# Carrier instruction after the Vector engine's waits: semaphore increment replaced by a small memset

A Trainium2 kernel in raw Bass, reviewed for correctness before it was run.

## The reference

~~~python
import numpy as np
import jax
import jax.numpy as jnp
def _softmax(x, axis=-1):
    return jax.nn.softmax(x, axis=axis)
def _gelu(x):
    return jax.nn.gelu(x, approximate=True)
def _silu(x):
    return jax.nn.silu(x)
def _sigmoid(x):
    return jax.nn.sigmoid(x)
def _layernorm(x, axis=-1, eps=1e-05):
    m = jnp.mean(x, axis=axis, keepdims=True)
    v = jnp.var(x, axis=axis, keepdims=True)
    return (x - m) / jnp.sqrt(v + eps)
def _scatter_add(tgt, idx, src, axis=0):
    return tgt.at[idx].add(src)
def _segment_sum(src, seg, n):
    return jax.ops.segment_sum(src, seg, n)
kernel_name = 'mk_adj_resnorm_d4_adj_r2_8c9fa1'
def setup_inputs(seed: int=0):
    np.random.seed(seed)
    _w = jnp.asarray
    def _rec_inputs():
        import jax
        import jax.numpy as jnp
        _gk = jax.random.key(seed)
        x = 7.22e-05 + 1 * jax.random.normal(jax.random.fold_in(_gk, 1), (16, 512, 256), jnp.float32)
        _a = jax.random.bernoulli(jax.random.fold_in(_gk, 2), 0.03125, (16, 512, 512))
        adj = _a.astype(jnp.int32)
        return (x, adj)
    x, adj = _rec_inputs()
    def _L0_gnn_setup():
        import jax, jax.numpy as jnp
        import numpy as np
        NEG_INF = -1000000000.0
        ALPHA = 0.1
        key = jax.random.key(seed)
        k1, k2, k3, k4, k5 = jax.random.split(key, 5)
        B, N, Din, Dout = (8, 1024, 256, 256)
        features = jax.random.normal(k1, (B, N, Din), dtype=jnp.float32)
        graph = jax.random.randint(k2, (B, N, N), 0, 2, dtype=jnp.int64)
        lim_w = 1.414 * np.sqrt(6.0 / (Din + Dout))
        w = jax.random.uniform(k3, (Din, Dout), jnp.float32, -lim_w, lim_w)
        lim_a = 1.414 * np.sqrt(6.0 / (Dout + 1))
        a1 = jax.random.uniform(k4, (Dout, 1), jnp.float32, -lim_a, lim_a)
        a2 = jax.random.uniform(k5, (Dout, 1), jnp.float32, -lim_a, lim_a)
        return {'features': features, 'graph': graph, 'w': w, 'a1': a1, 'a2': a2}
    _L0_gnn_all = _L0_gnn_setup()
    _L0_gnn_in = {k: v for k, v in _L0_gnn_all.items() if k in ('w', 'a1', 'a2')}
    del _L0_gnn_all
    def _L1_gnn_setup():
        import jax, jax.numpy as jnp
        import numpy as np
        L = 3
        D = 256
        B, N = (8, 512)
        EPS = 1e-05
        def layernorm(x, gamma, beta):
            mu = jnp.mean(x, axis=-1, keepdims=True)
            var = jnp.var(x, axis=-1, keepdims=True)
            return (x - mu) * jax.lax.rsqrt(var + EPS) * gamma + beta
        key = jax.random.key(seed)
        ks = jax.random.split(key, 12)
        s = 1.0 / np.sqrt(D)
        node_features = jax.random.normal(ks[0], (B, N, D), dtype=jnp.float32)
        adjacency_matrix = jax.random.randint(ks[1], (B, N, N), 0, 2, dtype=jnp.int32)
        return {'node_features': node_features, 'adjacency_matrix': adjacency_matrix, 'attn_w': jax.random.normal(ks[2], (L, 2 * D), dtype=jnp.float32) * (1.0 / np.sqrt(2 * D)), 'attn_b': jax.random.normal(ks[3], (L,), dtype=jnp.float32) * 0.01, 'W1': jax.random.normal(ks[4], (L, D, 4 * D), dtype=jnp.float32) * s, 'b1': jnp.zeros((L, 4 * D), dtype=jnp.float32), 'W2': jax.random.normal(ks[5], (L, 4 * D, D), dtype=jnp.float32) * (1.0 / np.sqrt(4 * D)), 'b2': jnp.zeros((L, D), dtype=jnp.float32), 'g1': jnp.ones((L, D), dtype=jnp.float32), 'beta1': jnp.zeros((L, D), dtype=jnp.float32), 'g2': jnp.ones((L, D), dtype=jnp.float32), 'beta2': jnp.zeros((L, D), dtype=jnp.float32)}
    _L1_gnn_all = _L1_gnn_setup()
    _L1_gnn_in = {k: v for k, v in _L1_gnn_all.items() if k in ('attn_w', 'attn_b', 'W1', 'b1', 'W2', 'b2', 'g1', 'beta1', 'g2', 'beta2')}
    del _L1_gnn_all
    def _L2_gnn_setup():
        import jax, jax.numpy as jnp
        import numpy as np
        ALPHA = 0.2
        K_NUM = 16
        NEG_INF = -9000000000000000.0
        key = jax.random.key(seed)
        k1, k2, k3, k4 = jax.random.split(key, 4)
        B, N, F_in, F_out = (4, 1024, 256, 256)
        h = jax.random.normal(k1, (B, N, F_in), dtype=jnp.float32)
        adj = jax.random.randint(k2, (B, N, N), 0, 2, dtype=jnp.int32)
        def xavier(k, shape, gain=1.414):
            fan_in, fan_out = (shape[0], shape[1])
            bound = gain * np.sqrt(6.0 / (fan_in + fan_out))
            return jax.random.uniform(k, shape, jnp.float32, -bound, bound)
        W = xavier(k3, (F_in, F_out))
        a = xavier(k4, (2 * F_out, 1))
        return {'h': h, 'adj': adj, 'W': W, 'a': a}
    _L2_gnn_all = _L2_gnn_setup()
    _L2_gnn_in = {k: v for k, v in _L2_gnn_all.items() if k in ('W', 'a')}
    del _L2_gnn_all
    def _L3_gnn_setup():
        import jax, jax.numpy as jnp
        import numpy as np
        B, N, D = (8, 512, 256)
        NH = 8
        DK = D // NH
        key = jax.random.key(seed)
        ks = jax.random.split(key, 6)
        x = jax.random.normal(ks[0], (B, N, D), dtype=jnp.float32)
        adj = jax.random.randint(ks[1], (B, N, N), 0, 2, dtype=jnp.int32)
        adj = jnp.maximum(adj, jnp.eye(N, dtype=jnp.int32)[None])
        s = 1.0 / np.sqrt(D)
        Wq = jax.random.normal(ks[2], (D, D), dtype=jnp.float32) * s
        Wk = jax.random.normal(ks[3], (D, D), dtype=jnp.float32) * s
        Wv = jax.random.normal(ks[4], (D, D), dtype=jnp.float32) * s
        Wo = jax.random.normal(ks[5], (D, D), dtype=jnp.float32) * s
        return {'x': x, 'adj': adj, 'Wq': Wq, 'Wk': Wk, 'Wv': Wv, 'Wo': Wo}
    _L3_gnn_all = _L3_gnn_setup()
    _L3_gnn_in = {k: v for k, v in _L3_gnn_all.items() if k in ('Wq', 'Wk', 'Wv', 'Wo')}
    del _L3_gnn_all
    return {'x': x, 'adj': adj, 'L0_gnn_w': _L0_gnn_in['w'], 'L0_gnn_a1': _L0_gnn_in['a1'], 'L0_gnn_a2': _L0_gnn_in['a2'], 'L1_gnn_attn_w': _L1_gnn_in['attn_w'], 'L1_gnn_attn_b': _L1_gnn_in['attn_b'], 'L1_gnn_W1': _L1_gnn_in['W1'], 'L1_gnn_b1': _L1_gnn_in['b1'], 'L1_gnn_W2': _L1_gnn_in['W2'], 'L1_gnn_b2': _L1_gnn_in['b2'], 'L1_gnn_g1': _L1_gnn_in['g1'], 'L1_gnn_beta1': _L1_gnn_in['beta1'], 'L1_gnn_g2': _L1_gnn_in['g2'], 'L1_gnn_beta2': _L1_gnn_in['beta2'], 'L2_gnn_W': _L2_gnn_in['W'], 'L2_gnn_a': _L2_gnn_in['a'], 'L3_gnn_Wq': _L3_gnn_in['Wq'], 'L3_gnn_Wk': _L3_gnn_in['Wk'], 'L3_gnn_Wv': _L3_gnn_in['Wv'], 'L3_gnn_Wo': _L3_gnn_in['Wo']}
def reference(x, adj, L0_gnn_w, L0_gnn_a1, L0_gnn_a2, L1_gnn_attn_w, L1_gnn_attn_b, L1_gnn_W1, L1_gnn_b1, L1_gnn_W2, L1_gnn_b2, L1_gnn_g1, L1_gnn_beta1, L1_gnn_g2, L1_gnn_beta2, L2_gnn_W, L2_gnn_a, L3_gnn_Wq, L3_gnn_Wk, L3_gnn_Wv, L3_gnn_Wo):
    import jax
    import jax.numpy as jnp
    def _L0_gnn_ref(features, graph, w, a1, a2):
        import jax, jax.numpy as jnp
        import numpy as np
        NEG_INF = -1000000000.0
        ALPHA = 0.1
        hidden = jnp.einsum('bni,io->bno', features, w)
        s1 = hidden @ a1
        s2 = hidden @ a2
        e = jax.nn.leaky_relu(s1 + jnp.swapaxes(s2, 1, 2), negative_slope=ALPHA)
        e = jnp.where(graph == 0, NEG_INF, e)
        attn = jax.nn.softmax(e, axis=-1)
        h_prime = jnp.einsum('bij,bjo->bio', attn, hidden)
        return jax.nn.elu(h_prime)
    def _L1_gnn_ref(node_features, adjacency_matrix, attn_w, attn_b, W1, b1, W2, b2, g1, beta1, g2, beta2):
        import jax, jax.numpy as jnp
        import numpy as np
        L = 3
        D = 256
        B, N = (8, 512)
        EPS = 1e-05
        def layernorm(x, gamma, beta):
            mu = jnp.mean(x, axis=-1, keepdims=True)
            var = jnp.var(x, axis=-1, keepdims=True)
            return (x - mu) * jax.lax.rsqrt(var + EPS) * gamma + beta
        n = adjacency_matrix.shape[-1]
        mask = adjacency_matrix.astype(jnp.float32) + jnp.eye(n, dtype=jnp.float32) > 0
        x = node_features
        d = x.shape[-1]
        for l in range(attn_w.shape[0]):
            si = x @ attn_w[l, :d]
            sj = x @ attn_w[l, d:]
            scores = si[:, :, None] + sj[:, None, :] + attn_b[l]
            scores = jnp.where(scores >= 0, scores, 0.2 * scores)
            scores = jnp.where(mask, scores, -jnp.inf)
            attn = jax.nn.softmax(scores, axis=-1)
            agg = jnp.einsum('bij,bjd->bid', attn, x)
            h = layernorm(x + agg, g1[l], beta1[l])
            ff = jax.nn.gelu(h @ W1[l] + b1[l], approximate=False) @ W2[l] + b2[l]
            x = layernorm(h + ff, g2[l], beta2[l])
        return x
    def _L2_gnn_ref(h, adj, W, a):
        import jax, jax.numpy as jnp
        import numpy as np
        ALPHA = 0.2
        K_NUM = 16
        NEG_INF = -9000000000000000.0
        F_out = W.shape[1]
        Wh = jnp.einsum('bnf,fo->bno', h, W)
        a1, a2 = (a[:F_out, 0], a[F_out:, 0])
        e_src = Wh @ a1
        e_dst = Wh @ a2
        e = e_src[:, :, None] + e_dst[:, None, :]
        e = jnp.where(e > 0, e, ALPHA * e)
        e = jnp.where(adj > 0, e, NEG_INF)
        attention = jax.nn.softmax(e, axis=2)
        topk_vals = jax.lax.top_k(attention, K_NUM)[0]
        kth = topk_vals[:, :, -1:]
        attention = jnp.where(attention < kth, 0.0, attention)
        h_prime = jnp.einsum('bij,bjo->bio', attention, Wh)
        return jax.nn.elu(h_prime)
    def _L3_gnn_ref(x, adj, Wq, Wk, Wv, Wo):
        import jax, jax.numpy as jnp
        import numpy as np
        B, N, D = (8, 512, 256)
        NH = 8
        DK = D // NH
        b, n, d = x.shape
        sqrt_dk = jnp.asarray(np.sqrt(DK), dtype=x.dtype)
        def heads(t):
            return t.reshape(b, n, NH, DK).transpose(0, 2, 1, 3)
        q = heads(x @ Wq)
        k = heads(x @ Wk)
        v = heads(x @ Wv)
        scores = jnp.einsum('bhnd,bhmd->bhnm', q, k) / sqrt_dk
        mask = adj.astype(bool)[:, None]
        scores = jnp.where(mask, scores, -jnp.inf)
        attn = jax.nn.softmax(scores, axis=-1)
        out = jnp.einsum('bhnm,bhmd->bhnd', attn, v)
        out = out.transpose(0, 2, 1, 3).reshape(b, n, d)
        return jax.nn.relu(out) @ Wo
    x = _layernorm(x + _L0_gnn_ref(x, adj, L0_gnn_w, L0_gnn_a1, L0_gnn_a2), axis=-1)
    x = _layernorm(x + _L1_gnn_ref(x, adj, L1_gnn_attn_w, L1_gnn_attn_b, L1_gnn_W1, L1_gnn_b1, L1_gnn_W2, L1_gnn_b2, L1_gnn_g1, L1_gnn_beta1, L1_gnn_g2, L1_gnn_beta2), axis=-1)
    x = _layernorm(x + _L2_gnn_ref(x, adj, L2_gnn_W, L2_gnn_a), axis=-1)
    x = _layernorm(x + _L3_gnn_ref(x, adj, L3_gnn_Wq, L3_gnn_Wk, L3_gnn_Wv, L3_gnn_Wo), axis=-1)
    return x
_drawn_inputs = setup_inputs
def setup_inputs(seed=0):
    import zlib
    import numpy as np
    out = dict(_drawn_inputs(seed))
    spreads = {'L1_gnn_b1': (0.0, 0.1),
     'L1_gnn_b2': (0.0, 0.1),
     'L1_gnn_g1': (1.0, 0.2),
     'L1_gnn_beta1': (0.0, 0.1),
     'L1_gnn_g2': (1.0, 0.2),
     'L1_gnn_beta2': (0.0, 0.1)}
    factors = {'L1_gnn_attn_b': 64.0}
    for name, (base, spread) in spreads.items():
        noise = np.random.default_rng([zlib.crc32(name.encode()), seed]).standard_normal(out[name].shape)
        drawn = base * np.exp(spread * noise) if base else spread * noise
        out[name] = jnp.asarray(drawn.astype(out[name].dtype))
    for name, factor in factors.items():
        out[name] = (out[name] * factor).astype(out[name].dtype)
    return out
~~~

## The kernel before

This version passed the check below.

Parts that the change does not touch are left out, as marked.

~~~python
from contextlib import ExitStack
import concourse.bass as bass
from concourse import mybir
F32 = mybir.dt.float32
BF16 = mybir.dt.bfloat16
F32R = mybir.dt.float32r
I32 = mybir.dt.int32
ALU = mybir.AluOpType
ACT = mybir.ActivationFunctionType
P = 128
MASKED = 1e30
LOWEST = -3e38
HIGHEST = 3e38
EPS = 1e-5
TOPK = 16
ALPHA = {"L0": 0.1, "L1.0": 0.2, "L1.1": 0.2, "L1.2": 0.2, "L2": 0.2}
SLOTS = 2
class Batch:
    def __init__(self, it, ahead):
        self.it, self.ahead = it, ahead
    def times(self, count, plus=0):
        return self.it * count + (self.ahead * count + plus)
# ... lines 23 to 37 left out
def build(nc, x, adj, w0, a01, a02, attn_w, attn_b, w1, b1, w2, b2, g1, beta1, g2, beta2,
          w2g, a2g, wq, wk, wv, wo, out):
    B, N, D = x.shape
    L, _, F = w1.shape
    NT = N // P
    DC = D // P
    FC = F // P
    FQ = FC // 4
    HN = N // 2
    HT = NT // 2
    NH = 8
    DK = D // NH
    HPC = P // DK
    DA = D + 2
    PAIRS = B // SLOTS
    L1K = [f"L1.{l}" for l in range(L)]
    GRAPH = ["L0", "L2"]
    ATT = ["L0"] + L1K + ["L2"]
    QUADS = [(m, half, i) for m in range(DC) for half in range(2) for i in range(HT)]
    NQ = len(QUADS)
    NK = HPC * NQ
    GROUPS = 2 * DC
    HALF = [
# ... lines 61 to 115 left out
    FILLERS = {("L3", "v1"): 12}
# ... lines 117 to 128 left out
    with ExitStack() as ctx:
        def sb(name, shape, dt=F32):
            return ctx.enter_context(nc.sbuf_tensor(name, shape, dt))
        def pair(name, shape, dt=F32):
            return [sb(f"{name}_{s}", shape, dt) for s in range(SLOTS)]
        def sem(name):
            return ctx.enter_context(nc.semaphore(name))
        def signal(name, events, first=0):
            return Events([sem(f"{name}_{s}") for s in range(SLOTS)], events, first)
        ident = sb("ident", [P, P])
        no_diag = sb("no_diag", [P, P], BF16)
        minus_half = sb("minus_half", [P, HT])
        w0_sb = sb("w0_sb", [P, DC, DA])
        wg_sb = sb("wg_sb", [P, DC, DA])
        aw_sb = sb("aw_sb", [P, DC, 2])
        awr_sb = sb("awr_sb", [P, L - 1, 2, D])
        ab_sb = sb("ab_sb", [P, L, NT, 2])
        w1_sb = sb("w1_sb", [P, L, DC, F])
        b1_sb = sb("b1_sb", [P, L, FC])
        w2_sb = sb("w2_sb", [P, L, FC, D])
        g1t_sb = sb("g1t_sb", [P, L, DC])
        beta1t_sb = sb("beta1t_sb", [P, L, DC])
        g1_sb = sb("g1_sb", [P, L, D])
        c1_sb = sb("c1_sb", [P, L, D])
        g2_sb = sb("g2_sb", [P, L, D])
        beta2_sb = sb("beta2_sb", [P, L, D])
        wq_sb = sb("wq_sb", [P, DC, D])
        wk_sb = sb("wk_sb", [P, DC, D])
        wv_sb = sb("wv_sb", [P, DC, D])
        wo_sb = sb("wo_sb", [P, DC, D])
        head_rows = sb("head_rows", [HPC, P])
        PT2 = sb("PT2", [P, HPC, NT, HN])
        gT = pair("gT", [P, FC, HN])
        HX = pair("HX", [P, NT, D])
        X = pair("X", [P, NT, D])
        X1 = pair("X1", [P, NT, D])
        R = pair("R", [P, NT, D])
        XT = pair("XT", [P, DC, N])
        V = pair("V", [P, NT, DA])
        T = pair("T", [P, NT, N])
        PT = pair("PT", [P, NT, N])
# ... lines 170 to 200 left out
        work = [[ctx.enter_context(nc.psum_tensor(f"work_{s}_{i}", [P, N], F32)) for i in range(2)]
                for s in range(SLOTS)]
        acc = [[ctx.enter_context(nc.psum_tensor(f"acc_{s}_{i}", [P, HT, D], F32)) for i in range(2)]
# ... lines 204 to 206 left out
        WEIGHTS = ["L0"] + L1K + ["L2"]
# ... lines 208 to 226 left out
        assert turn.per_batch % 2 == 0
        per_bank = turn.per_batch // 2
        filled = [[sem(f"filled_{s}_{i}") for i in range(2)] for s in range(SLOTS)]
        evacuated = [[sem(f"evacuated_{s}_{i}") for i in range(2)] for s in range(SLOTS)]
        acc_uses = [(k, 1) for k in ["L0"] + [k + c for k in L1K for c in ("", " ffn")] + ["L2"]] + [("scores 0", 1)]
        acc_uses = [list(acc_uses) for h in range(2)]
        for q in range(NQ):
            if q + 1 < NQ:
                for h in range(2):
                    acc_uses[h] += [(f"scores {q + 1}", 1)]
            if q % 2 == 0 and q:
                acc_uses[0] += [(f"outputs {q // 2 - 1}", 1)]
            if q + 1 == NQ:
                acc_uses[1] += [("rdenT 0", 1)]
            for h in range(2):
                acc_uses[h] += [(f"pT {q}", 1)]
        acc_uses[0] += [("rden 0", 1), ("L3", 1)]
        acc_uses[1] += [(f"outputs {GROUPS - 1}", 1), ("L3", 1)]
        acc_filled = [signal(f"acc_filled{h}", acc_uses[h]) for h in range(2)]
        acc_evacuated = [signal(f"acc_evacuated{h}", acc_uses[h], first=1) for h in range(2)]
        def place_of(q, r):
            return (r + 1) % HPC if q % 2 == 0 and q else r
        neg_max_ready = signal("neg_max_ready", [(k, NT) for k in ATT])
        summed = signal("summed", [(k, NT) for k in ATT])
        max_done = signal("max_done", [(k, NT) for k in ATT])
        neg_row_ready = signal("neg_row_ready", [("L2", NT)])
        edge_step = signal("edge_step", [("L0", 2)])
        topk_step = signal("topk_step", [("L2", 3 * NT)])
        lrelu_done = signal("lrelu_done", [(k, NT) for k in ATT])
        row_summed = signal("row_summed", [(k, 2 * NT) for k in L1K[1:]])
        scored = signal("scored", [(k, 2) for k in L1K[1:]])
        exp_done = signal("exp_done", [(k, NT) for k in ATT] + [("heads", NK)])
        kept = signal("kept", [("L2", NT)])
        rden_ready = signal("rden_ready", [(k, 2) for k in ATT] + [("m0", 1), ("m1", 1)])
        elu_done = signal("elu_done", [(k, 2) for k in GRAPH])
        norms = [("L0", 2)] + [(k + c, 2) for k in L1K for c in (" h", " x")][:-1]
        norms += [(L1K[-1] + " x", 1), ("L1", 1)] * 2 + [("L2", 2), ("L3", 2)]
        sum_ready = signal("sum_ready", norms)
        stats_ready = signal("stats_ready", norms)
        mean_ready = signal("mean_ready", norms)
        var_ready = signal("var_ready", norms)
        rstd_ready = signal("rstd_ready", norms)
        normed = signal("normed", norms)
        affines = [(k + c, 2) for k in L1K for c in (" h", " x")][:-1]
        affine_half = signal("affine_half", affines)
        affine_done = signal("affine_done", affines)
        first_normed = signal("first_normed", [("L3", 1)])
        x1_shifted = signal("x1_shifted", [("L1", 1)])
        def hold(eng, name="vector"):
            eng.sem_inc(held[name], 1)
        class Use:
            def __init__(self, s, it, key, n=0):
                i = turn.index(key, n)
                self.bank = work[s][i % 2]
                self.filled, self.evacuated = filled[s][i % 2], evacuated[s][i % 2]
                self.turn = it.times(per_bank, i // 2 + 1)
        class HeadUse:
            def __init__(self, s, it, place, name):
                if place < 2:
                    self.bank = flat(acc[s][place])
                    self.filled, self.filled_at = acc_filled[place].sems[s], acc_filled[place].value(it, name)
                    self.evacuated, self.done = acc_evacuated[place].sems[s], acc_evacuated[place].value(it, name)
                    self.free = acc_evacuated[place].value(it, name) - 1
                else:
                    u = Use(s, it, name, place - 2)
                    self.bank, self.filled, self.filled_at = u.bank[:], u.filled, u.turn
                    self.evacuated, self.free, self.done = u.evacuated, u.turn, u.turn + 1
        def target_score(s, key, t):
            return s12[s][:, t, 0:1] if key in L1K else V[s][:, t, D:D + 1]
        def tiles(half):
            return range(half * HT, (half + 1) * HT)
        def half_rows(half):
            return slice(half * HT, (half + 1) * HT)
        SOURCE = {"L0": HX, "L1.0": X1, "L1.1": X, "L1.2": X, "L2": X1, "L3": X1}
        MADE_BY = {"L1.0": "L0", "L2": "L1", "L3": "L2"}
        def walk(it, order, stages):
            for s, ahead, stage, key in order:
                if stage in stages:
                    stages[stage](s, Batch(it, ahead), key)
        def walk_opening(order, stages, wait_weights):
            left = list(WEIGHTS)
            for s, ahead, stage, key in order:
                if stage in stages:
                    while key in left:
                        wait_weights(left.pop(0))
                    stages[stage](s, Batch(0, ahead), key)
            for key in left:
                wait_weights(key)
        N_LOADS = {"L0": 3, "L2": 2 + 4} | {k: 2 + 5 + 4 for k in L1K}
        N_LOADS[L1K[0]] += 2 * DC
        N_CONSTS = 8
        N_FOLDED = {"L0": 2 * DC + 1, "L2": 2 * DC} | {L1K[0]: 4} | {k: 7 for k in L1K[1:]}
        block = ctx.enter_context(nc.Block())
        @block.sync
        def _(sp):
            n_loads = {k: 0 for k in WEIGHTS}
            def load(key, dst, src):
# ... lines 324 to 364 left out
            def load_next(s, it, key):
                if it.is_number(PAIRS - 1):
                    return
                sp.wait_ge(kept.sems[s], kept.value(it, "L2", NT - 1))
                hold(sp, "sync")
                load_x(s, it.next())
            def store(half):
                def stage(s, it, key):
                    sp.wait_ge(normed.sems[s], normed.value(it, "L3", half))
                    hold(sp, "sync")
                    there = out[it.times(SLOTS, s)].rearrange("(t p) d -> p t d", p=P)
                    sp.dma_start(there[:, half_rows(half), :], X[s][:, half_rows(half), :]).then_inc(sent.sems[s], 16)
# ... lines 377 to 386 left out
        def _(pool):
# ... lines 388 to 406 left out
            def wait_weights(key):
                pool.wait_ge(loaded[key], 16 * N_LOADS[key])
                hold(pool, "gpsimd")
                pool.wait_ge(folded[key], N_FOLDED[key])
                hold(pool, "gpsimd")
            def rsqrt(s, it, key, half):
                pool.wait_ge(var_ready.sems[s], var_ready.value(it, key, half))
# ... lines 414 to 443 left out
            def x_affine(half):
                def stage(s, it, key):
                    if key == L1K[-1]:
                        return
                    if key == L1K[0] and half == 0:
                        pool.wait_ge(sent.sems[s], it.times(32, 32))
                        hold(pool, "gpsimd")
                    pool.wait_ge(scored.sems[s], scored.value(it, L1K[L1K.index(key) + 1], half))
                    hold(pool, "gpsimd")
                    affine(s, it, key + " x", half, X[s], g2_sb, beta2_sb)
                    if key == L1K[0] and half == 1:
# ... lines 455 to 458 left out
            def load_next(s, it, key):
                if it.is_number(PAIRS - 1):
                    return
                pool.wait_ge(max_done.sems[s], max_done.value(it, L1K[-1], NT - 1))
                hold(pool, "gpsimd")
                load_adj(s, it.next())
            stages = {"load": load_next, "sum0": after_sum(0), "sum1": after_sum(1), "ha0": h_affine(0), "ha1": h_affine(1),
                      "xsum0": after_xsum(0), "xsum1": after_xsum(1), "xnorm0": after_x(0), "xnorm1": after_x(1), "xa0": x_affine(0), "xa1": x_affine(1),
                      "ysum0": after_sum(0), "ysum1": after_sum(1)}
            walk_opening(opening, stages, wait_weights)
            with pool.Fori(0, PAIRS - 1) as it:
                walk(it, to_a, stages)
                walk(it + 1, to_b, stages)
            walk(PAIRS - 1, closing, stages)
        @block.vector
        def _(dve):
            def fold_sources(w, a, first):
                for c in range(DC):
                    for half in range(2):
                        last = dve.tensor_tensor_reduce(PT2[:, 2 + half, first + c, :], w[:, c, 0:D], a[half], 1.0, 0.0,
                                                        ALU.mult, ALU.add, w[:, c, D + half:D + half + 1])
                        last.then_inc(folded["L0" if w is w0_sb else "L2"], 1)
            def wait_weights(key):
                dve.wait_ge(loaded[key], 16 * N_LOADS[key])
                hold(dve)
                if key == "L0":
                    fold_sources(w0_sb, [PT2[:, 0, half, 0:D] for half in range(2)], 0)
                    dve.wait_ge(folded[key], 2 * DC)
                    dve.tensor_scalar(w0_sb[:, :, D], w0_sb[:, :, D], -1.0, None, ALU.mult).then_inc(folded[key], 1)
                elif key == "L2":
                    fold_sources(wg_sb, [PT2[:, 0, 2 + half, :] for half in range(2)], DC)
                else:
                    l = L1K.index(key)
                    dve.tensor_tensor(c1_sb[:, l], c1_sb[:, l], PT2[:, 1, l, 0:D], ALU.add).then_inc(folded[key], 1)
                    bias = PT2[:, 1, 3, l:l + 1].broadcast_to([P, NT])
                    if l == 0:
                        dve.tensor_scalar(aw_sb[:, :, 0], aw_sb[:, :, 0], -1.0, None, ALU.mult).then_inc(folded[key], 1)
                        dve.memset(ab_sb[:, l], 0.0).then_inc(folded[key], 1)
                        dve.wait_ge(folded[key], 3)
                        dve.tensor_scalar(ab_sb[:, l, :, 0], bias, -1.0, None, ALU.mult).then_inc(folded[key], 1)
                    else:
                        row = awr_sb[:, l - 1]
                        shifts = PT2[:, 1, 3, 2 * P - 2 * l:2 * P - 2 * l + 2]
                        dve.tensor_scalar(row[:, 0], row[:, 0], -1.0, None, ALU.mult).then_inc(folded[key], 1)
                        dve.wait_ge(folded[key], 2)
                        hold(dve)
                        for k in range(2):
                            dve.tensor_tensor_reduce(PT2[:, 2 + k, l - 1, :], row[:, k], beta2_sb[:, l - 1], 1.0, 0.0, ALU.mult, ALU.add,
                                                     shifts[:, k:k + 1]).then_inc(folded[key], 1)
                        dve.wait_ge(folded[key], 4)
                        dve.tensor_tensor(row, row, g2_sb[:, l - 1:l].broadcast_to([P, 2, D]), ALU.mult).then_inc(folded[key], 1)
                        dve.tensor_tensor(ab_sb[:, l, :, 0], shifts[:, 0:1].broadcast_to([P, NT]), bias, ALU.subtract)\
                            .then_inc(folded[key], 1)
                        dve.tensor_copy(ab_sb[:, l, :, 1], shifts[:, 1:2].broadcast_to([P, NT])).then_inc(folded[key], 1)
                    dve.wait_ge(folded[key], N_FOLDED[key])
            dve.wait_ge(consts, N_CONSTS)
            for s in range(SLOTS):
                dve.memset(den[s][:], 0.0).then_inc(evacuated[s][0], 1)
                dve.memset(rden[s][:], 0.0).then_inc(evacuated[s][1], 1)
                dve.memset(edge_nan[s][:], 0.0).then_inc(acc_evacuated[0].sems[s], 1)
                dve.memset(has_edge[s][:], 0.0).then_inc(acc_evacuated[1].sems[s], 1)
            def make_masks(s, it, key):
                dve.wait_ge(adj_in.sems[s], adj_in.value(it, "L0", 15))
                dve.tensor_scalar(pos0[s][:], pos1[s][:], 0.0, MASKED, ALU.is_equal, ALU.mult).then_inc(masked.sems[s], 1)
                dve.wait_ge(masked.sems[s], masked.value(it, "L0", 0))
                dve.tensor_copy(pos1[s][:], pos0[s][:]).then_inc(masked.sems[s], 1)
                dve.wait_ge(masked.sems[s], masked.value(it, "L0", 1))
                for t in range(NT):
                    last = dve.tensor_tensor(pos1[s][:, t, t * P:(t + 1) * P], pos0[s][:, t, t * P:(t + 1) * P],
                                             no_diag[:], ALU.mult)
                last.then_inc(masked.sems[s], 1)
                dve.wait_ge(masked.sems[s], masked.value(it, "L0", 2))
            def x_transposed(half):
                def stage(s, it, key):
                    cols = slice(0, N) if half is None else slice(half * HN, (half + 1) * HN)
                    u = Use(s, it, f"xT {key}" if half is None else f"xT{half} {key}", 1)
                    dve.wait_ge(u.filled, u.turn)
                    there, here = XT[s][:, 1, cols], u.bank[:, 0:cols.stop - cols.start]
                    dve.tensor_copy(there, here).then_inc(u.evacuated, 1)
                return stage
            def scores_of_x(s, it, key):
                u = Use(s, it, f"s {key}")
                dve.wait_ge(u.filled, u.turn)
                dve.tensor_tensor(s12[s][:], u.bank[:, 0:NT * 2].rearrange("p (t k) -> p t k", k=2),
                                  ab_sb[:, L1K.index(key)], ALU.add).then_inc(u.evacuated, 1)
            def scores_of_rows(half):
                def stage(s, it, key):
                    l = L1K.index(key)
                    dve.wait_ge(normed.sems[s], normed.value(it, L1K[l - 1] + " x", half))
                    hold(dve)
                    for t in tiles(half):
                        for k in range(2):
                            dve.tensor_tensor_reduce(T[s][:, t, k * D:(k + 1) * D], HX[s][:, t, :], awr_sb[:, l - 1, k], 1.0,
                                                     0.0, ALU.mult, ALU.add, row_sums(s)[:, t, k:k + 1])\
                                .then_inc(row_summed.sems[s], 1)
                    dve.wait_ge(row_summed.sems[s], row_summed.value(it, key, (half + 1) * 2 * HT - 1))
                    at = half_rows(half)
                    dve.tensor_tensor(s12[s][:, at, :], row_sums(s)[:, at, :], ab_sb[:, l, at, :], ALU.add)\
                        .then_inc(scored.sems[s], 1)
                return stage
            def leaky_relu(half):
                def stage(s, it, key):
                    pos = pos1 if key in L1K else pos0
                    for t in tiles(half):
                        dve.wait_ge(summed.sems[s], summed.value(it, key, t))
                        hold(dve)
                        if key == "L2":
                            dve.tensor_tensor_reduce(T[s][:, t, :], T[s][:, t, :], pos[s][:, t, :], 1.0, LOWEST,
                                                     ALU.subtract, ALU.max, row_max[s][:, t:t + 1]).then_inc(max_done.sems[s], 1)
                        else:
                            dve.tensor_tensor_reduce(T[s][:, t, :], T[s][:, t, :], pos[s][:, t, :], 1.0, HIGHEST,
                                                     ALU.add, ALU.min, neg_row[s][:, t:t + 1]).then_inc(max_done.sems[s], 1)
                    for t in tiles(half):
                        dve.wait_ge(max_done.sems[s], max_done.value(it, key, t))
                        if key == "L2":
                            dve.tensor_scalar(neg_row[s][:, t:t + 1], row_max[s][:, t:t + 1], -1.0, None, ALU.mult)\
                                .then_inc(neg_row_ready.sems[s], 1)
                        dve.scalar_tensor_tensor(T[s][:, t, :], T[s][:, t, :], ALPHA[key], T[s][:, t, :], ALU.mult,
                                                 ALU.max if key == "L2" else ALU.min).then_inc(lrelu_done.sems[s], 1)
                        if key == "L2":
                            dve.wait_ge(neg_row_ready.sems[s], neg_row_ready.value(it, key, t))
                            hold(dve)
                        dve.scalar_tensor_tensor(neg_max[s][:, t:t + 1], neg_row[s][:, t:t + 1], ALPHA[key],
                                                 neg_row[s][:, t:t + 1], ALU.mult, ALU.min).then_inc(neg_max_ready.sems[s], 1)
                    if key == "L0" and half == 1:
                        edges(s, it)
                return stage
            def edges(s, it):
                dve.tensor_scalar(has_edge[s][:], neg_row[s][:], 0.5 * MASKED, None, ALU.is_lt)\
                    .then_inc(edge_step.sems[s], 1)
                dve.wait_ge(edge_step.sems[s], edge_step.value(it, "L0", 0))
                dve.reciprocal(edge_nan[s][:], has_edge[s][:]).then_inc(edge_step.sems[s], 1)
                dve.wait_ge(edge_step.sems[s], edge_step.value(it, "L0", 1))
                dve.tensor_tensor(edge_nan[s][:], edge_nan[s][:], has_edge[s][:], ALU.mult)
            def topk(t):
                def stage(s, it, key):
                    left = XT[s][:, t % DC, :]
                    dve.wait_ge(lrelu_done.sems[s], lrelu_done.value(it, key, t))
                    hold(dve)
                    dve.max(top[s][:, t, 0:8], T[s][:, t, :]).then_inc(topk_step.sems[s], 1)
                    dve.wait_ge(topk_step.sems[s], topk_step.value(it, "L2", 3 * t))
                    hold(dve)
                    dve.match_replace(left, top[s][:, t, 0:8], T[s][:, t, :], LOWEST).then_inc(topk_step.sems[s], 1)
                    dve.wait_ge(topk_step.sems[s], topk_step.value(it, "L2", 3 * t + 1))
                    hold(dve)
                    dve.max(top[s][:, t, 8:16], left).then_inc(topk_step.sems[s], 1)
                return stage
            def keep(t):
                def stage(s, it, key):
                    dve.wait_ge(topk_step.sems[s], topk_step.value(it, "L2", 3 * t + 2))
                    hold(dve)
                    dve.wait_ge(exp_done.sems[s], exp_done.value(it, key, t))
                    dve.scalar_tensor_tensor(T[s][:, t, :], T[s][:, t, :], top[s][:, t, TOPK - 1:TOPK],
                                             weight_tile(s, t), ALU.is_ge, ALU.mult).then_inc(kept.sems[s], 1)
                return stage
            def weights_transposed(t):
                def stage(s, it, key):
                    if t % HT == HT - 1:
                        half = t // HT
                        at = half_rows(half)
                        dve.wait_ge(exp_done.sems[s], exp_done.value(it, key, t))
                        dve.reciprocal(rden[s][:, at], den[s][:, at]).then_inc(rden_ready.sems[s], 1)
                    if t % 2:
                        u = Use(s, it, f"pT {key}", t)
                        dve.wait_ge(u.filled, u.turn)
                        dve.tensor_copy(PT[s][:, :, t * P:(t + 1) * P], u.bank[:].rearrange("p (j n) -> p j n", j=NT))\
                            .then_inc(u.evacuated, 1)
                return stage
            def statistics(s, it, key, half):
                dve.wait_ge(sum_ready.sems[s], sum_ready.value(it, key, half))
                for t in tiles(half):
                    last = dve.bn_stats(stats[s][:, t, :], R[s][:, t, :])
                last.then_inc(stats_ready.sems[s], 1)
                dve.wait_ge(stats_ready.sems[s], stats_ready.value(it, key, half))
                hold(dve)
                for t in tiles(half):
                    last = dve.bn_aggr(mean_var[s][:, t, :], stats[s][:, t, :])
                last.then_inc(mean_ready.sems[s], 1)
                dve.wait_ge(mean_ready.sems[s], mean_ready.value(it, key, half))
                at = half_rows(half)
                dve.tensor_scalar(var_eps[s][:, at], mean_var[s][:, at, 1], EPS, None, ALU.add).then_inc(var_ready.sems[s], 1)
            def normalize(s, it, key, half, dst):
                dve.wait_ge(rstd_ready.sems[s], rstd_ready.value(it, key, half))
                for t in tiles(half):
                    last = dve.tensor_scalar(dst[:, t, :], R[s][:, t, :], mean_var[s][:, t, 0:1], rstd[s][:, t:t + 1],
                                             ALU.subtract, ALU.mult)
                last.then_inc(normed.sems[s], 1)
            def aggregated(half):
                def stage(s, it, key):
                    at = half_rows(half)
                    if key in L1K:
                        if key in L1K[1:]:
                            dve.wait_ge(affine_done.sems[s], affine_done.value(it, L1K[L1K.index(key) - 1] + " x", half))
                        dve.wait_ge(rden_ready.sems[s], rden_ready.value(it, key, half))
                        dve.wait_ge(acc_filled[half].sems[s], acc_filled[half].value(it, key))
                        for t in tiles(half):
                            last = dve.scalar_tensor_tensor(R[s][:, t, :], acc[s][half][:, t % HT, :], rden[s][:, t:t + 1],
                                                            SOURCE[key][s][:, t, :], ALU.mult, ALU.add)
                        last.then_inc(sum_ready.sems[s], 1)
                        statistics(s, it, key + " h", half)
                        dve.sem_inc(acc_evacuated[half].sems[s], 1)
                    else:
                        dve.wait_ge(acc_evacuated[half].sems[s], acc_evacuated[half].value(it, key))
                        dve.scalar_tensor_tensor(R[s][:, at, :], T[s][:, at, 0:D], 1.0, R[s][:, at, :], ALU.min, ALU.add)\
                            .then_inc(elu_done.sems[s], 1)
                        dve.wait_ge(elu_done.sems[s], elu_done.value(it, key, half))
                        dve.scalar_tensor_tensor(R[s][:, at, :], R[s][:, at, :], -1.0, SOURCE[key][s][:, at, :], ALU.add, ALU.add)\
                            .then_inc(sum_ready.sems[s], 1)
                        statistics(s, it, key, half)
                return stage
            def norm(half):
                def stage(s, it, key):
                    if key in L1K:
                        normalize(s, it, key + " h", half, HX[s])
                    else:
                        normalize(s, it, key, half, X[s] if key == "L3" else X1[s])
                return stage
            def h_transposed(half):
                def stage(s, it, key):
                    l = L1K.index(key)
                    u = Use(s, it, f"hT{half} {key}", 1)
                    dve.wait_ge(u.filled, u.turn)
                    dve.tensor_scalar(XT[s][:, 1, half * HN:(half + 1) * HN], u.bank[:, 0:HN], g1t_sb[:, l, 1:2],
                                      beta1t_sb[:, l, 1:2], ALU.mult, ALU.add).then_inc(u.evacuated, 1)
                return stage
            def after_ffn(half):
                def stage(s, it, key):
                    at = half_rows(half)
                    dve.wait_ge(affine_done.sems[s], affine_done.value(it, key + " h", half))
                    dve.wait_ge(acc_filled[half].sems[s], acc_filled[half].value(it, key + " ffn"))
                    dve.tensor_tensor(R[s][:, at, :], acc[s][half][:], R[s][:, at, :], ALU.add).then_inc(sum_ready.sems[s], 1)
                    statistics(s, it, key + " x", half)
                    dve.sem_inc(acc_evacuated[half].sems[s], 1)
                return stage
            def x_norm(half):
                def stage(s, it, key):
                    if key != L1K[-1]:
                        normalize(s, it, key + " x", half, HX[s])
                        return
                    dve.wait_ge(rstd_ready.sems[s], rstd_ready.value(it, key + " x", half))
                    for t in tiles(half):
                        last = dve.scalar_tensor_tensor(HX[s][:, t, :], R[s][:, t, :], mean_var[s][:, t, 0:1],
                                                        g2_sb[:, L - 1, :], ALU.subtract, ALU.mult)
                    last.then_inc(normed.sems[s], 1)
                    dve.wait_ge(x1_shifted.sems[s], x1_shifted.value(it, "L1"))
                    dve.wait_ge(normed.sems[s], normed.value(it, key + " x", half))
                    for t in tiles(half):
                        last = dve.scalar_tensor_tensor(R[s][:, t, :], HX[s][:, t, :], rstd[s][:, t:t + 1],
                                                        X1[s][:, t, :], ALU.mult, ALU.add)
                    last.then_inc(sum_ready.sems[s], 1)
                    statistics(s, it, "L1", half)
                return stage
            def keys(m):
                def stage(s, it, key):
                    u = Use(s, it, "k L3", m)
                    dve.wait_ge(u.filled, u.turn)
                    dve.tensor_copy(k_sb[s][:, m, :], u.bank[:]).then_inc(u.evacuated, 1)
                return stage
            def head_scores(q, part):
                m, half, i = QUADS[q]
                def stage(s, it, key):
                    for r in range(2 * part, 2 * part + 2):
                        n = HPC * q + r
                        use = HeadUse(s, it, r, f"scores {q}")
                        dve.wait_ge(use.filled, use.filled_at)
                        hold(dve)
                        dve.tensor_tensor_reduce(score_tile(s, n), use.bank, pos0[s][:, half * HT + i, :], 1.0, HIGHEST,
                                                 ALU.add, ALU.min, head_min[s][:, n:n + 1]).then_inc(use.evacuated, 1)
                return stage
            def head_transposed(n):
                q, r = n // HPC, n % HPC
                m, half, i = QUADS[q]
                def stage(s, it, key):
                    use = HeadUse(s, it, place_of(q, r), f"pT {q}")
                    dve.wait_ge(use.filled, use.filled_at)
                    dve.tensor_copy(PT2[:, r, :, i * P:(i + 1) * P], use.bank.rearrange("p (j n) -> p j n", j=NT))\
                        .then_inc(use.evacuated, 1)
                return stage
            def heads_reciprocal(m):
                def stage(s, it, key):
                    dve.wait_ge(exp_done.sems[s], exp_done.value(it, "heads", (m + 1) * NK // DC - 1))
                    dve.reciprocal(rden3[s][:, m], den3[s][:, m]).then_inc(rden_ready.sems[s], 1)
                return stage
            def heads_normed(s, it, key):
                last = HeadUse(s, it, 3, "rden 1")
                dve.wait_ge(last.filled, last.filled_at)
                outputs = HeadUse(s, it, 0, f"outputs {GROUPS - 2}")
                dve.wait_ge(outputs.evacuated, outputs.done)
                dve.tensor_tensor(XT[s][:, 1, 0:HN], XT[s][:, 1, 0:HN], last.bank[:, 0:HN], ALU.mult)\
                    .then_inc(first_normed.sems[s], 1)
                use = HeadUse(s, it, 0, "rden 0")
                dve.wait_ge(use.filled, use.filled_at)
                dve.tensor_tensor(XT[s][:, 0, :], XT[s][:, 0, :], use.bank, ALU.mult).then_inc(use.evacuated, 1)
            def last_normed(s, it, key):
                use = HeadUse(s, it, 1, f"outputs {GROUPS - 1}")
                dve.wait_ge(use.filled, use.filled_at)
                last = HeadUse(s, it, 3, "rden 1")
                dve.wait_ge(last.evacuated, last.done)
                dve.scalar_tensor_tensor(XT[s][:, 1, HN:N], use.bank[:, 0:HN], 0.0, chunks(R[s][:])[:, 1, HN:N],
                                         ALU.max, ALU.mult).then_inc(use.evacuated, 1)
            def after_proj(half):
                def stage(s, it, key):
                    dve.wait_ge(acc_filled[half].sems[s], acc_filled[half].value(it, "L3"))
                    for t in tiles(half):
                        last = dve.scalar_tensor_tensor(R[s][:, t, :], X1[s][:, t, :], edge_nan[s][:, t:t + 1],
                                                        acc[s][half][:, t % HT, :], ALU.mult, ALU.add)
                    last.then_inc(sum_ready.sems[s], 1)
                    statistics(s, it, "L3", half)
                    dve.sem_inc(acc_evacuated[half].sems[s], 1)
                return stage
            stages = {"masks": make_masks, "xT": x_transposed(None), "xT0": x_transposed(0), "xT1": x_transposed(1),
                      "s": scores_of_x, "sx0": scores_of_rows(0), "sx1": scores_of_rows(1), "mx0": leaky_relu(0), "mx1": leaky_relu(1),
                      "sum0": aggregated(0), "sum1": aggregated(1), "norm0": norm(0), "norm1": norm(1),
                      "hT0": h_transposed(0), "hT1": h_transposed(1), "xsum0": after_ffn(0), "xsum1": after_ffn(1),
# ... lines 773 to 1157 left out
_INS = ["x", "adj", "L0_gnn_w", "L0_gnn_a1", "L0_gnn_a2", "L1_gnn_attn_w", "L1_gnn_attn_b", "L1_gnn_W1",
        "L1_gnn_b1", "L1_gnn_W2", "L1_gnn_b2", "L1_gnn_g1", "L1_gnn_beta1", "L1_gnn_g2", "L1_gnn_beta2",
        "L2_gnn_W", "L2_gnn_a", "L3_gnn_Wq", "L3_gnn_Wk", "L3_gnn_Wv", "L3_gnn_Wo"]
def kernel(**inputs):
# ... lines 1162 to 1166 left out
    for name in _INS:
        a = np.ascontiguousarray(inputs[name])
        arrays[f"in_{name}"] = a
        args.append(nc.dram_tensor(f"in_{name}", a.shape, mybir.dt.from_np(a.dtype), kind="ExternalInput").ap())
    out = nc.dram_tensor("out", arrays["in_x"].shape, F32, kind="ExternalOutput").ap()
# ... lines 1172 to 1175 left out
~~~

## The change

The Vector engine's stages place a carrier instruction between certain semaphore waits and the reductions, top-k steps and statistics that follow. Until now the carrier was an increment of the `held` semaphore. This version gives those stages a `mark()` helper that writes zero to a one-column SBUF tile, `marked`, so that the carrier is an ordinary engine instruction. The other engines, and the weight preparation on the Vector engine, keep `hold`.

~~~diff
--- before.py
+++ after.py
@@ -271,8 +271,9 @@
         affine_half = signal("affine_half", affines)
         affine_done = signal("affine_done", affines)
         first_normed = signal("first_normed", [("L3", 1)])
         x1_shifted = signal("x1_shifted", [("L1", 1)])
+        marked = sb("marked", [P, 1])
         def hold(eng, name="vector"):
             eng.sem_inc(held[name], 1)
         class Use:
             def __init__(self, s, it, key, n=0):
@@ -510,8 +511,10 @@
                         dve.tensor_tensor(ab_sb[:, l, :, 0], shifts[:, 0:1].broadcast_to([P, NT]), bias, ALU.subtract)\
                             .then_inc(folded[key], 1)
                         dve.tensor_copy(ab_sb[:, l, :, 1], shifts[:, 1:2].broadcast_to([P, NT])).then_inc(folded[key], 1)
                     dve.wait_ge(folded[key], N_FOLDED[key])
+            def mark():
+                dve.memset(marked[:], 0.0)
             dve.wait_ge(consts, N_CONSTS)
             for s in range(SLOTS):
                 dve.memset(den[s][:], 0.0).then_inc(evacuated[s][0], 1)
                 dve.memset(rden[s][:], 0.0).then_inc(evacuated[s][1], 1)
@@ -544,9 +547,9 @@
             def scores_of_rows(half):
                 def stage(s, it, key):
                     l = L1K.index(key)
                     dve.wait_ge(normed.sems[s], normed.value(it, L1K[l - 1] + " x", half))
-                    hold(dve)
+                    mark()
                     for t in tiles(half):
                         for k in range(2):
                             dve.tensor_tensor_reduce(T[s][:, t, k * D:(k + 1) * D], HX[s][:, t, :], awr_sb[:, l - 1, k], 1.0,
                                                      0.0, ALU.mult, ALU.add, row_sums(s)[:, t, k:k + 1])\
@@ -560,9 +563,9 @@
                 def stage(s, it, key):
                     pos = pos1 if key in L1K else pos0
                     for t in tiles(half):
                         dve.wait_ge(summed.sems[s], summed.value(it, key, t))
-                        hold(dve)
+                        mark()
                         if key == "L2":
                             dve.tensor_tensor_reduce(T[s][:, t, :], T[s][:, t, :], pos[s][:, t, :], 1.0, LOWEST,
                                                      ALU.subtract, ALU.max, row_max[s][:, t:t + 1]).then_inc(max_done.sems[s], 1)
                         else:
@@ -576,9 +579,9 @@
                         dve.scalar_tensor_tensor(T[s][:, t, :], T[s][:, t, :], ALPHA[key], T[s][:, t, :], ALU.mult,
                                                  ALU.max if key == "L2" else ALU.min).then_inc(lrelu_done.sems[s], 1)
                         if key == "L2":
                             dve.wait_ge(neg_row_ready.sems[s], neg_row_ready.value(it, key, t))
-                            hold(dve)
+                            mark()
                         dve.scalar_tensor_tensor(neg_max[s][:, t:t + 1], neg_row[s][:, t:t + 1], ALPHA[key],
                                                  neg_row[s][:, t:t + 1], ALU.mult, ALU.min).then_inc(neg_max_ready.sems[s], 1)
                     if key == "L0" and half == 1:
                         edges(s, it)
@@ -593,21 +596,21 @@
             def topk(t):
                 def stage(s, it, key):
                     left = XT[s][:, t % DC, :]
                     dve.wait_ge(lrelu_done.sems[s], lrelu_done.value(it, key, t))
-                    hold(dve)
+                    mark()
                     dve.max(top[s][:, t, 0:8], T[s][:, t, :]).then_inc(topk_step.sems[s], 1)
                     dve.wait_ge(topk_step.sems[s], topk_step.value(it, "L2", 3 * t))
-                    hold(dve)
+                    mark()
                     dve.match_replace(left, top[s][:, t, 0:8], T[s][:, t, :], LOWEST).then_inc(topk_step.sems[s], 1)
                     dve.wait_ge(topk_step.sems[s], topk_step.value(it, "L2", 3 * t + 1))
-                    hold(dve)
+                    mark()
                     dve.max(top[s][:, t, 8:16], left).then_inc(topk_step.sems[s], 1)
                 return stage
             def keep(t):
                 def stage(s, it, key):
                     dve.wait_ge(topk_step.sems[s], topk_step.value(it, "L2", 3 * t + 2))
-                    hold(dve)
+                    mark()
                     dve.wait_ge(exp_done.sems[s], exp_done.value(it, key, t))
                     dve.scalar_tensor_tensor(T[s][:, t, :], T[s][:, t, :], top[s][:, t, TOPK - 1:TOPK],
                                              weight_tile(s, t), ALU.is_ge, ALU.mult).then_inc(kept.sems[s], 1)
                 return stage
@@ -629,9 +632,9 @@
                 for t in tiles(half):
                     last = dve.bn_stats(stats[s][:, t, :], R[s][:, t, :])
                 last.then_inc(stats_ready.sems[s], 1)
                 dve.wait_ge(stats_ready.sems[s], stats_ready.value(it, key, half))
-                hold(dve)
+                mark()
                 for t in tiles(half):
                     last = dve.bn_aggr(mean_var[s][:, t, :], stats[s][:, t, :])
                 last.then_inc(mean_ready.sems[s], 1)
                 dve.wait_ge(mean_ready.sems[s], mean_ready.value(it, key, half))
@@ -720,9 +723,9 @@
                     for r in range(2 * part, 2 * part + 2):
                         n = HPC * q + r
                         use = HeadUse(s, it, r, f"scores {q}")
                         dve.wait_ge(use.filled, use.filled_at)
-                        hold(dve)
+                        mark()
                         dve.tensor_tensor_reduce(score_tile(s, n), use.bank, pos0[s][:, half * HT + i, :], 1.0, HIGHEST,
                                                  ALU.add, ALU.min, head_min[s][:, n:n + 1]).then_inc(use.evacuated, 1)
                 return stage
             def head_transposed(n):
~~~

## The check

The check is the build for the chip, then a run in the instruction-level simulator with its race detector on. The run must end, and the outputs must be finite and agree with the reference within bounds. The ways it can end:

A. it passes
B. a data race: two accesses to the same memory (SBUF, PSUM or DRAM) that nothing orders, a PSUM bank conflict among them
C. a semaphore race: a wait that different increments can meet, or an increment or clear that is not ordered with a wait and can change what the wait sees
D. deadlock or hang: instructions wait on each other for ever, whether the build finds the cycle, the simulator stops, or the run times out
E. NaN or inf turns up in an output or on the way
F. wrong values: finite, but they differ from the reference by more than the check allows
G. a read of memory that was never written or still holds another tile's data, or an access out of bounds
H. the build refuses the kernel: no space, an operand or instruction that the hardware rules do not allow, or a check of the builder such as low-precision accumulation
I. the chip stops the program with an error

## The review, before the run

**What the carrier must do.** After `dve.wait_ge(...)`, the carrier takes the wait and the real instruction follows it in the same in-order queue. A memset can do that as well as a `sem_inc` can. The pattern already occurs: in `aggregated`, the second `scalar_tensor_tensor` of the loop has no wait of its own and relies on the one before the first. No producer-to-consumer edge is lost by the swap.

**Semaphore counts.** `mark()` carries no `then_inc`. `filled`, `evacuated`, `topk_step`, `max_done`, `stats_ready` and the rest keep their counts. Only `held["vector"]` gets fewer increments, and no shown line waits on it. There is no new cycle.

**Values, shapes and reads.** `marked` is `[P, 1]` F32, starts at partition 0 and is never read. Nothing can reach the outputs, and no uninitialised read or NaN can come from it. A memset to SBUF is a legal Vector instruction.

**Space.** The new tile needs 4 bytes per partition, or a little more with padding. SBUF looks well filled: the visible tensors come to about 190 KiB, and more are declared in lines not shown. A refusal over one column is possible but unlikely.

**The tile itself.** `marked` is one buffer, not a `pair` and not indexed by `t`, `r` or slot. Every `mark()` writes the same bytes, so each pair of successive marks is a write after write. Each pair needs an order that comes from a completion.

Pairs that are ordered:
- In `statistics`, the mark follows a wait on `stats_ready`. The Vector engine raises that on its own `bn_stats`, issued after all earlier marks.
- Within one `topk`, `dve.max(...).then_inc(topk_step...)` and the wait on it lie between the first and second marks. `match_replace` does the same for the second and third.

Pairs that are not ordered:
- In the first loop of `leaky_relu`, t = 0 runs wait `summed`(0), memset `marked`, then `tensor_tensor_reduce` raising `max_done`. Next, t = 1 runs wait `summed`(1), memset `marked`. `summed` is not raised by any visible Vector code. The `max_done` waits come only in the second loop, after both marks. Nothing visible says that the t = 0 memset finished before the t = 1 memset writes.
- In `head_scores`, r and r + 1 each wait on `use.filled` of a different bank. That is the fill side, and the `use.evacuated` just raised is not waited on between the two marks. Each call has such a pair.
- In `topk(t)`, the wait on `lrelu_done`(t) does not cover the mark issued after that increment in the L2 branch of `leaky_relu`.

**Does program order on one engine suffice?** The kernel's own code says it does not. In `make_masks`, `dve.tensor_copy(pos1[s][:], pos0[s][:])` is followed by a wait on `masked` 1. The next `tensor_tensor` then writes the diagonal blocks of `pos1` and reads only `pos0` and `no_diag`. That wait can serve only a write after write on the same engine.

In `wait_weights`, `dve.memset(ab_sb[:, l], 0.0)` is likewise followed by `dve.wait_ge(folded[key], 3)` before column 0 is rewritten. Unused reduction outputs go to separate places, as in `PT2[:, 2 + half, first + c, :]`. The Trainium skill's "VectorE: DVE Perf Modes" also says that the drain between Vector instructions is not a data-visibility fence. It measures this for a read after a write, so it supports the point only in part.

The old `hold` touched no memory, so the question never arose. Equal zeros make the overlap harmless in value, but a race detector judges accesses, not values.

**Least trusted place.** The `mark()` in the first loop of `leaky_relu`, reached in the opening and again on every trip, with `head_scores` next. The version would pass only if the detector treats same-engine writes as ordered.

Chances: A 0.19, B 0.72, C 0.02, D 0.01, E 0.005, F 0.005, G 0.01, H 0.03, I 0.01.

Forecast: B

## The result

The version failed with a data race.

~~~text
RaceCondition: Single-core race (core 0)
WRITE(marked) without proper synchronization with prior op WRITE(marked) which is DVE instruction #25, but this WRITE is only synchronized with DVE instructions through #24.
Prior Instruction I-903 : DVE Memset wait:S[summed_0]>=1 out=[dt.float32@marked_set:[[1, 128], [1, 1]]] mode=Const constant=0 
Current Instruction I-906 : DVE Memset wait:S[summed_0]>=2 out=[dt.float32@marked_set:[[1, 128], [1, 1]]] mode=Const constant=0 
~~~

## The repair

A later version passed the same check. Against the failing version:

~~~diff
--- before.py
+++ after.py
@@ -1,10 +1,11 @@
 from contextlib import ExitStack
+import itertools
 import concourse.bass as bass
 from concourse import mybir
 F32 = mybir.dt.float32
 BF16 = mybir.dt.bfloat16
 F32R = mybir.dt.float32r
 I32 = mybir.dt.int32
 ALU = mybir.AluOpType
 ACT = mybir.ActivationFunctionType
 P = 128
@@ -266,19 +267,19 @@
         mean_ready = signal("mean_ready", norms)
         var_ready = signal("var_ready", norms)
         rstd_ready = signal("rstd_ready", norms)
         normed = signal("normed", norms)
         affines = [(k + c, 2) for k in L1K for c in (" h", " x")][:-1]
         affine_half = signal("affine_half", affines)
         affine_done = signal("affine_done", affines)
         first_normed = signal("first_normed", [("L3", 1)])
         x1_shifted = signal("x1_shifted", [("L1", 1)])
-        marked = sb("marked", [P, 1])
+        marked = sb("marked", [P, 16], BF16)
         def hold(eng, name="vector"):
             eng.sem_inc(held[name], 1)
         class Use:
             def __init__(self, s, it, key, n=0):
                 i = turn.index(key, n)
                 self.bank = work[s][i % 2]
                 self.filled, self.evacuated = filled[s][i % 2], evacuated[s][i % 2]
                 self.turn = it.times(per_bank, i // 2 + 1)
         class HeadUse:
@@ -506,20 +507,22 @@
                         for k in range(2):
                             dve.tensor_tensor_reduce(PT2[:, 2 + k, l - 1, :], row[:, k], beta2_sb[:, l - 1], 1.0, 0.0, ALU.mult, ALU.add,
                                                      shifts[:, k:k + 1]).then_inc(folded[key], 1)
                         dve.wait_ge(folded[key], 4)
                         dve.tensor_tensor(row, row, g2_sb[:, l - 1:l].broadcast_to([P, 2, D]), ALU.mult).then_inc(folded[key], 1)
                         dve.tensor_tensor(ab_sb[:, l, :, 0], shifts[:, 0:1].broadcast_to([P, NT]), bias, ALU.subtract)\
                             .then_inc(folded[key], 1)
                         dve.tensor_copy(ab_sb[:, l, :, 1], shifts[:, 1:2].broadcast_to([P, NT])).then_inc(folded[key], 1)
                     dve.wait_ge(folded[key], N_FOLDED[key])
+            places = itertools.cycle(range(16))
             def mark():
-                dve.memset(marked[:], 0.0)
+                at = next(places)
+                dve.memset(marked[:, at:at + 1], 0.0)
             dve.wait_ge(consts, N_CONSTS)
             for s in range(SLOTS):
                 dve.memset(den[s][:], 0.0).then_inc(evacuated[s][0], 1)
                 dve.memset(rden[s][:], 0.0).then_inc(evacuated[s][1], 1)
                 dve.memset(edge_nan[s][:], 0.0).then_inc(acc_evacuated[0].sems[s], 1)
                 dve.memset(has_edge[s][:], 0.0).then_inc(acc_evacuated[1].sems[s], 1)
             def make_masks(s, it, key):
                 dve.wait_ge(adj_in.sems[s], adj_in.value(it, "L0", 15))
                 dve.tensor_scalar(pos0[s][:], pos1[s][:], 0.0, MASKED, ALU.is_equal, ALU.mult).then_inc(masked.sems[s], 1)
~~~

## Which parts matter

Each of these was run through the same check:

- only the part of the repair at lines 2 to 2 (from `import concourse.bass as bass`) of the failing version: failed with a data race, as before
- only the part of the repair at lines 275 to 275 (from `marked = sb("marked", [P, 1])`) of the failing version: failed with a data race, as before
- the repair without its part at lines 275 to 275 (from `marked = sb("marked", [P, 1])`) of the failing version: was refused by the build ("IndexError: slice (Some(1), Some(2), None) for dimension 1 is out of range [0, 1] for [128, 1] /   line 787, in _: walk_opening(opening, stages, wait_weights) /   line 314, in walk_opening: stages[stage](s, Batch(0, ahead), key)")
- the repair without its part at lines 515 to 516 (from `def mark():`) of the failing version: failed with a data race, as before

## Why

**The lines at fault.** The change adds one tile, `marked = sb("marked", [P, 1])`, and makes every carrier write it in full: `dve.memset(marked[:], 0.0)`. The `hold` it replaces in these stages was `eng.sem_inc(held[name], 1)`, which touches no SBUF. Every pair of successive marks thus became a write after write to the same bytes. No `then_inc` hangs on the memset, so no semaphore announces a mark's own completion. Without an explicit drain, it is known to be finished only when the engine waits, directly or through another engine, on something raised at the completion of a later Vector instruction.

**The pair that was reported.** Both instructions are memsets of `marked`, one with `wait:S[summed_0]>=1` and one with `wait:S[summed_0]>=2`. `summed` is declared with `(k, NT)` for each key of `ATT`, and "L0" comes first. If its values count from 1, as the numbers suggest (the `Events` class is left out), these are slot 0, "L0", tiles 0 and 1. With N = 512, NT is 4 and HT is 2, so both tiles belong to the first loop of `leaky_relu(0)` in the opening.

In code order that loop runs:
1. wait for `summed` 1, memset `marked`;
2. `tensor_tensor_reduce` on tile 0, raising `max_done`;
3. wait for `summed` 2, memset `marked`.

The waits on `max_done` stand in the second loop, after both marks. By the message, the second memset is ordered only after Vector instructions through #24, and the first memset is #25; the wait on `summed` 2 adds nothing that covers it. It falls one instruction outside what is known to be complete. Program order on the one engine does not close the gap in this checker.

**What the repair does.** Two parts work together:
- `marked = sb("marked", [P, 16], BF16)` provides sixteen columns.
- `places = itertools.cycle(range(16))`, with `at = next(places)` and `dve.memset(marked[:, at:at + 1], 0.0)`, sends successive marks to different columns.

Neighbouring marks no longer share bytes. A column comes round only after sixteen marks, and by then waits on later Vector completions have covered the earlier write, as the passing check shows.

The runs of parts agree. The wide tile alone still races, because `marked[:]` then covers all sixteen columns. The repair without the new `mark` body races too. The repair without the wide tile is refused with an `IndexError`, because column 1 does not exist. The import alone changes nothing. It serves only to make `itertools` available; the repair without it was not run.

**The loop.** `cycle` advances while the program is emitted, so the columns repeat from trip to trip only as the emitted body has them. By the visible stages, one slot's batch emits 4 marks in `scores_of_rows`, 24 in `leaky_relu`, 12 in `topk`, 4 in `keep`, 20 in `statistics` and 32 in `head_scores`. That is 96, or 192 for two slots: twelve full rounds of sixteen. If the order lists, which are left out, walk each stage once per slot and trip, the rotation closes exactly at the back edge.

**Cure or silence.** The repair removes the overlap between neighbouring marks and hides nothing from the detector. No value was at stake in either version, since every mark writes zero and nothing reads the tile.

**Not settled.** No run shows whether fewer than sixteen columns would do, or whether BF16 matters. Only one pair was reported, so the runs do not say which other pairs would have been. Going back to `hold` is the earlier version, which passed.

## On a chip

No harm to the result is to be expected: the code writes the same zeros each time and nothing reads `marked`, so either order of landing leaves the same bytes. The Trainium skill's "VectorE: DVE Perf Modes" says the drain between Vector instructions does not make data visible, but it measures that for a read after a write; nothing shown measures two writes from one engine.

## The review in hindsight

The forecast was B, and the pair it named first is the pair reported: the t = 0 and t = 1 marks in the first loop of `leaky_relu`. Two steps decided it. One was to look at the scratch tile as a buffer in its own right: "`marked` is one buffer, not a `pair` and not indexed by `t`, `r` or slot." The other was to ask whether program order suffices and to take the answer from the kernel itself, where `make_masks` waits on `masked` between two Vector writes to `pos1` although nothing but a write after write is at stake.

One item claims more than the visible code supports. The `topk` pair is listed among those "that are not ordered", but the order lists are left out, so another stage with a covering wait might stand between `leaky_relu` and `topk`. No run reports on that pair, and the forecast did not depend on it.

## What to carry to other kernels

When an instruction that touches no memory is replaced by one that writes a dummy tile, treat that tile like any other buffer and check each write against the one before it. The race detector does not let program order on the Vector engine order two writes to the same bytes, and equal or unread values are no excuse; a wait or an explicit drain must show that the earlier write finished. Rotating the dummy through several columns passed here; where it is used, check that the tile is widened, that the index really rotates, and that a wait covers the earlier write of each column before that column is written again, across a loop's back edge too.
